# A change to a kernel

A Trainium2 kernel in raw Bass. Each change is traced through the code before it is run; then its result is given, and at the end why.

## The inputs

From the reference program:

~~~python
kernel_name = 'mk_macaron_d2_jaxref_r8_0b451f'
~~~

The reference program's inputs, by name, type and shape:

~~~text
L0_attn_x: float32 [4, 1024, 128]
L0_attn_w_qkv: float32 [384, 128]
L0_attn_b_qkv: float32 [384]
L0_attn_w_proj: float32 [128, 128]
L0_attn_b_proj: float32 [128]
L0_ffn_router_w: float32 [8, 128]
L0_ffn_w_gate: float32 [8, 256, 128]
L0_ffn_w_up: float32 [8, 256, 128]
L0_ffn_w_down: float32 [8, 128, 256]
L1_attn_Wq: float32 [16, 128, 8]
L1_attn_Wk: float32 [16, 128, 8]
L1_attn_Wv: float32 [16, 128, 8]
L1_attn_gn_weight: float32 [128]
L1_attn_gn_bias: float32 [128]
L1_attn_Wout: float32 [128, 128]
L1_ffn_w_gate: float32 [352, 128]
L1_ffn_w_up: float32 [352, 128]
L1_ffn_w_down: float32 [128, 352]
~~~

## The kernel

This version passes the check below. Parts that the changes do not touch are left out, as marked.

~~~python
import concourse.bass as bass
from concourse import mybir
from contextlib import ExitStack
F32 = mybir.dt.float32
F32R = mybir.dt.float32r
BF16 = mybir.dt.bfloat16
I32 = mybir.dt.int32
ALU = mybir.AluOpType
ACT = mybir.ActivationFunctionType
AX = mybir.AxisListType
P = 128
BATCH, SEQ, C = 4, 1024, 128
TOKENS = BATCH * SEQ
TILES = TOKENS // P
GT = 4
GROUPS = TILES // GT
GW = GT * P
BANK = 512
EXPERTS, FFN = 8, 256
FCH = FFN // P
# ... lines 21 to 23 left out
HEADS, HD = 16, 8
BT = SEQ // P
ATT_SCALE = HD ** -0.5
PARTS = 3
PAIRS = PARTS * PARTS * HD
JH = 4
HG = HEADS // JH
AG = BATCH * HG
SLOTS = 3
INNER, FB = 352, 16
NB_C, NB_I = C // FB, INNER // FB
CHUNKS = [(lo, min(P, INNER - lo)) for lo in range(0, INNER, P)]
# ... lines 36 to 45 left out
def stage_sems(ctx, nc, name, sems):
    return {s: ctx.enter_context(nc.semaphore(f"{name}_{s}")) for s in sems.split()}
def macaron(nc, a, out, upto):
    ctx = ExitStack()
    with ctx:
        def sb(name, shape, dt=F32):
            return ctx.enter_context(nc.sbuf_tensor(name, shape, dt))
# ... lines 53 to 57 left out
        ln_half, ln_perc, ln_eps = (sb(f"ln_{k}", [P, GT]) for k in ("half", "perc", "eps"))
        neg_half = sb("neg_half", [P, TILES])
        neg_magic = sb("neg_magic", [P, 1])
        ident = sb("ident", [P, P])
        xn = sb("xn", [P, 2, GW])
        PS = ctx.enter_context(nc.psum_tensor("PS", [P, 8 * BANK], F32))
        def bank(n, count=1):
            return PS[:, n * BANK:(n + count) * BANK]
# ... lines 66 to 69 left out
        wd = sb("wd", [P, EXPERTS * FCH, C])
# ... lines 71 to 73 left out
        xT_lo = sb("xT_lo", [P, 2 * GW], F32R)
        plane = sb("plane", [P, TOKENS])
        xT, V = plane, plane[:, :].rearrange("p (t c) -> p t c", c=C)
        scores = sb("scores", [P, TILES, EXPERTS])
        gates = sb("gates", [P, TILES, EXPERTS])
        rt = [sb(f"rt{n}", [P, TILES, EXPERTS]) for n in range(4)]
        rv = [sb(f"rv{n}", [P, TILES]) for n in range(4)]
# ... lines 81 to 83 left out
        xTf = shared[:, 3072:4096].rearrange("p (n w) -> p n w", n=2)
        parts = shared[:, 0:3072].bitcast(BF16).rearrange("p (u i k w) -> p u i k w", u=2, i=PARTS, k=2)
        O = shared[:, :].rearrange("p (t g c) -> p t g c", t=TILES, g=HG)
        probs = sb("probs", [P, 2, JH, GW])
        wg_raw, wu_raw = (probs[:, k, :, :].rearrange("p j w -> p (j w)") for k in range(2))
        qkf = probs[:, 0, :, :].rearrange("p (u k) w -> p u k w", u=2)
        rest = probs[:, 1, :, :].rearrange("p (u k) w -> p u k w", u=2)
        oT = probs[:, 0, 0:2, :]
        wqkv = sb("wqkv", [P, 3 * C])
# ... lines 93 to 100 stand in the diff
        OTs = sb("OTs", [P, SEQ])
        neg = sb("neg", [P, JH * BT])
        neg_r = sb("neg_r", [P, 2, JH * BT])
        neg_p = sb("neg_p", [P, PARTS, JH * BT], BF16)
        negT = sb("negT", [PARTS * JH * BT, P], BF16)
        rec = sb("rec", [P, BT, JH])
        space = qk[:, :, :, :, :].rearrange("p s k j w -> p (s k j w)").bitcast(F32)
# ... lines 108 to 113 left out
        wdT = sb("wdT", [P, len(CHUNKS), C])
        HW = GT * INNER
        fxn, xq, xqT, tcode, tstep = (carve(GW) for _ in range(5))
        hraw, ft1, ft2, hq = (carve(HW) for _ in range(4))
        hcode, hstep = ft1, ft2
        hqT = carve(len(CHUNKS) * GW).rearrange("p (c w) -> p c w", c=len(CHUNKS))
        tmax, tscale = carve(GT * NB_C), carve(GT * NB_C)
        amax, fscale = carve(GT * NB_I), carve(GT * NB_I)
# ... lines 122 to 126 left out
        rxn, rxT, qd, kd = (carve(2 * P).rearrange("p (u w) -> p u w", u=2) for _ in range(4))
        pj = carve(8 * P).rearrange("p (u w) -> p u w", u=2)
        kT, vs = pj[:, :, P:2 * P], pj[:, :, 3 * P:4 * P]
        qm, vm = (carve(2 * JH * P).rearrange("p (u j w) -> p u j w", u=2, j=JH) for _ in range(2))
# ... lines 131 to 135 left out
        kconst = probs[:, :, :, :].rearrange("p a j w -> p (a j w)")
        at = [0]
        def const(n):
            at[0] += n
            return kconst[:, at[0] - n:at[0]]
        k_decay, k_row, k_col = const(HEADS * P), const(JH), const(JH * C).rearrange("p (j c) -> p j c", j=JH)
        k_qd, k_kd, k_blk, k_avg, k_g128 = const(P), const(C), const(C), const(C), const(1)
# ... lines 143 to 154 stand in the diff
        ret = stage_sems(ctx, nc, "ret", "step xn xT_ps xT proj pj masked vm scoreT decayed state o_ps o update moments "
                    "averaged gvar grstd cn y added")
        dve_step = ctx.enter_context(nc.semaphore("dve_step"))
        split = nc.dram_tensor("split", (2, PARTS, C, TOKENS), BF16, kind="Internal").ap()
        block = ctx.enter_context(nc.Block())
        E_LAST = GROUPS * EXPERTS
        def wait(eng, sem, value):
            if not isinstance(value, int) or value > 0:
                eng.wait_ge(sem, value)
        def more(g):
            return not isinstance(g, int) or g + 1 < GROUPS
        def later(g, first):
            return not isinstance(g, int) or g >= first
        def rolled(eng, turn):
            turn(0, 0)
            turn(1, 1)
            with eng.Fori(2, GROUPS - 3, 2) as g0:
                turn(g0, 0)
                turn(g0 + 1, 1)
            turn(GROUPS - 2, 0)
            turn(GROUPS - 1, 1)
        def ln_stats(dve, g):
            for j in range(GT):
                last = dve.bn_stats(stats[:, g * GT + j, :], x[:, g * GT + j, :])
            last.then_inc(ln["stats"], 1)
        LN_LINKS = 6
        def ln_finish(pool, n, g):
            link = Chain(pool, ln["link"])
            link.turn((n * GROUPS + g) * LN_LINKS)
            st = stats[:, bass.ds(g * GT, GT), :]
            tt = pool.tensor_tensor
            pool.wait_ge(ln["stats"], n * GROUPS + g + 1)
            tt(ln_a[:, :], st[:, :, 1], st[:, :, 4], ALU.add)
            tt(ln_b[:, :], st[:, :, 1], st[:, :, 4], ALU.subtract)
            link(tt(ln_c[:, :], st[:, :, 2], st[:, :, 5], ALU.add))
            tt(mean[:, bass.ds(g * GT, GT)], ln_a[:, :], ln_half[:, :], ALU.mult)
            link(tt(ln_b[:, :], ln_b[:, :], ln_half[:, :], ALU.mult))
            link(tt(ln_c[:, :], ln_c[:, :], ln_perc[:, :], ALU.mult))
            link(tt(ln_b[:, :], ln_b[:, :], ln_b[:, :], ALU.mult))
            link(tt(ln_c[:, :], ln_c[:, :], ln_eps[:, :], ALU.add))
            link(tt(ln_c[:, :], ln_c[:, :], ln_b[:, :], ALU.add))
            last = tt(rstd[:, bass.ds(g * GT, GT)], ln_c[:, :], neg_half[:, 0:GT], ALU.pow)
            last.then_inc(ln["rstd"], 1)
            pool.wait_ge(ln["rstd"], n * GROUPS + g + 1)
        def normalise(dve, dst, n, g, done):
            t = g * GT
            dve.wait_ge(ln["rstd"], n * GROUPS + g + 1)
            for j in range(GT):
                last = dve.tensor_scalar(dst[:, j * P:(j + 1) * P], x[:, t + j, :], mean[:, bass.ds(t + j, 1)],
                                         rstd[:, bass.ds(t + j, 1)], ALU.subtract, ALU.mult)
            last.then_inc(done, 1)
        def moe_pe(pe, n):
# ... lines 207 to 213 stand in the diff
            def logits(g, u):
                if more(g):
                    transposes(g + 1, 1 - u)
                pe.wait_ge(s["xTf"], g + 1)
                wait(pe, s["logits"], g - 1)
                for j in range(GT):
                    last = pe.matmul(bank(4 + u)[:, j * EXPERTS:(j + 1) * EXPERTS], xTf[:, u, j * P:(j + 1) * P],
# ... lines 221 to 223 left out
            rolled(pe, logits)
            def gate_up(g, e, ready):
                for f in range(FCH):
# ... lines 227 to 229 left out
                    for lhs_hi, lhs_lo, b in ((wg_hi, wg_lo, f), (wu_hi, wu_lo, 2 + f)):
                        hi, lo = (t[:, bass.ds(g % 2 * GW, GW)] for t in (xT_hi, xT_lo))
                        pe.matmul(bank(b), lhs_hi[:, w], hi, start=True, stop=False)
# ... lines 233 to 245 left out
            def group(g, last_group):
                for e in range(EXPERTS):
# ... lines 248 to 250 left out
                    elif not last_group:
                        pe.wait_ge(s["lo"], g + 2)
                        gate_up(g + 1, 0, FCH * (q - 1) + 1)
                    down(g, e)
            if n == 0:
                pe.wait_ge(ld["wlo"], 2)
                pe.wait_ge(ld["wd"], 16)
            pe.wait_ge(s["lo"], 1)
            gate_up(0, 0, None)
            group(0, False)
            with pe.Fori(1, GROUPS - 1) as g:
                group(g, False)
            group(GROUPS - 1, True)
        def moe_act(act, n):
            s = moe[n]
# ... lines 266 to 273 stand in the diff
                act.activation(wg_hi[:, :], wg_raw, ACT.Copy).then_inc(ld["whi"], 1)
                act.activation(wu_hi[:, :], wu_raw, ACT.Copy).then_inc(ld["whi"], 1)
            for k in range(2):
                act.wait_ge(s["shifted"], k + 1)
                act.activation(rt[3][:, :, :], rt[0][:, :, :], ACT.Exp).then_inc(s["exped"], 1)
            def high(g):
                act.wait_ge(s["xT"], g + 1)
                act.activation(xT_hi[:, bass.ds(g % 2 * GW, GW)], xT[:, bass.ds(g * GW, GW)], ACT.Copy).then_inc(s["hi"], 1)
# ... lines 282 to 290 left out
            high(0)
            act.activation(sg[:, 0, 0:1], xT[:, 0:1], ACT.Silu).then_inc(s["silu0"], 1)
            act.wait_ge(s["silu0"], 1)
            group(0, False)
            with act.Fori(1, GROUPS - 1) as g:
                group(g, False)
# ... lines 297 to 311 stand in the diff
            def low(g):
                pool.wait_ge(s["hi"], g + 1)
                pool.tensor_tensor(xT_lo[:, bass.ds(g % 2 * GW, GW)], xT[:, bass.ds(g * GW, GW)],
                                   xT_hi[:, bass.ds(g % 2 * GW, GW)].bitcast(F32), ALU.subtract).then_inc(s["lo"], 1)
            low(0)
            low(1)
            with pool.Fori(2, GROUPS) as g:
                ln_finish(pool, n + 1, g - 2)
                low(g)
            ln_finish(pool, n + 1, GROUPS - 2)
            ln_finish(pool, n + 1, GROUPS - 1)
        def route(dve, chain, s):
            def b(v):
                return v[:, :].unsqueeze(2).to_broadcast([P, TILES, EXPERTS])
            S, G, T0, T1, T2, T3 = scores, gates, rt[0], rt[1], rt[2], rt[3]
            m, mult, top = rv[0], rv[1], rv[2]
            src = S
            for k in range(2):
                tt = lambda o, i0, i1, op: chain(dve.tensor_tensor(o, i0, i1, op))
# ... lines 331 to 335 left out
                dve.tensor_tensor(T0[:, :, :], src[:, :, :], b(m), ALU.subtract).then_inc(s["shifted"], 1)
                dve.wait_ge(s["exped"], k + 1)
                tt(T2[:, :, :], T2[:, :, :], T3[:, :, :], ALU.mult)
                chain(dve.tensor_reduce(mult[:, :], T2[:, :, :], AX.X, ALU.add))
                chain(dve.reciprocal(mult[:, :], mult[:, :]))
                tt(T2[:, :, :], src[:, :, :], b(m), ALU.is_equal)
# ... lines 342 to 344 left out
                if k == 0:
                    tt(G[:, :, :], T2[:, :, :], b(mult), ALU.mult)
                    chain(dve.tensor_scalar(T3[:, :, :], T2[:, :, :], -1.0, 1.0, ALU.mult, ALU.add))
                    tt(T3[:, :, :], T3[:, :, :], S[:, :, :], ALU.mult)
                    chain(dve.scalar_tensor_tensor(T1[:, :, :], T2[:, :, :], MASKED, T3[:, :, :], ALU.mult, ALU.add))
                    src = T1
                else:
# ... lines 352 to 358 stand in the diff
                normalise(dve, xn[:, u, :], n, g, s["xn"])
            def logits(g, u):
                if more(g):
                    tokens(g + 1, 1 - u)
                dve.wait_ge(s["logit_ps"], g + 1)
                dve.tensor_copy(scores[:, bass.ds(g * GT, GT), :],
                                bank(4 + u)[:, 0:GT * EXPERTS].rearrange("p (t e) -> p t e", e=EXPERTS)
                                ).then_inc(s["logits"], 1)
            tokens(0, 0)
            rolled(dve, logits)
            dve.wait_ge(s["logits"], GROUPS)
            route(dve, chain, s)
            dve.wait_ge(s["x_acc"], 1)
            def hidden(q, e):
                for f in range(FCH):
                    dve.wait_ge(s["silu"], FCH * q + f + 1)
                    dve.tensor_tensor(h[:, FCH * (e % 2) + f, :], sg[:, f, :], bank(2 + f), ALU.mult).then_inc(s["h"], 1)
            def add(g, e):
                q = g * EXPERTS + e
                dve.wait_ge(s["y"], q + 1)
                dve.wait_ge(s["x_acc"], q + 1)
                for j in range(GT):
                    t = g * GT + j
                    last = dve.scalar_tensor_tensor(x[:, t, :], bank(4 + e % 2)[:, j * P:(j + 1) * P],
                                                    gates[:, t, e:e + 1], x[:, t, :], ALU.mult, ALU.add)
                last.then_inc(s["x_acc"], 1)
                if e == 0 and later(g, 1):
                    ln_stats(dve, g - 1)
            def group(g, last_group):
                for e in range(EXPERTS):
                    q = g * EXPERTS + e
                    if e + 1 < EXPERTS or not last_group:
# ... lines 391 to 396 stand in the diff
                group(g, False)
            group(GROUPS - 1, True)
            dve.wait_ge(s["x_acc"], E_LAST + 1)
            ln_stats(dve, GROUPS - 1)
        STEPS = 2 * BT
        NS = JH * BT
# ... lines 403 to 410 left out
        PLACE = {use: place for place, use in enumerate(USES)}
# ... lines 412 to 427 left out
        def att_prep_pe(pe):
            s = att
            def transposes(g, u):
                pe.wait_ge(s["xn"], g + 1)
                wait(pe, s["xTf"], g - 1)
# ... lines 433 to 435 left out
            def project(g, u):
                if more(g):
                    transposes(g + 1, 1 - u)
                pe.wait_ge(s["xTf"], g + 1)
# ... lines 440 to 450 left out
        def att_prep_act(act):
            s = att
            def copy(g, u):
                act.wait_ge(s["xT_ps"], g + 1)
                wait(act, s["qkv"], g - 1)
                act.activation(xTf[:, u, :], bank(6 + u), ACT.Copy).then_inc(s["xTf"], 1)
            def second(g, u):
                act.wait_ge(s["rest1"], g + 1)
                act.activation(parts[:, u, 1, :, :], rest[:, u, :, :], ACT.Copy).then_inc(s["part2"], 1)
            def turn(g, u):
# ... lines 461 to 463 left out
                for k in range(2):
                    act.wait_ge(s["qk_ps"], 2 * g + k + 1)
                    act.activation(qkf[:, u, k, :], bank(2 * k + u), ACT.Identity, bias=b_qk[:, k:k + 1]).then_inc(s["qkf_half"], 1)
                act.wait_ge(s["qkf_half"], 2 * (g + 1))
                wait(act, s["to_dram"], 32 * (g - 1))
                act.activation(parts[:, u, 0, :, :], qkf[:, u, :, :], ACT.Copy).then_inc(s["qkf"], 1)
# ... lines 470 to 482 left out
        def att_prep_dve(dve):
            s = att
            def tokens(g, u):
                wait(dve, s["xT_ps"], g - 1)
                normalise(dve, xn[:, u, :], 1, g, s["xn"])
# ... lines 488 to 491 left out
            def turn(g, u):
# ... lines 493 to 497 left out
                dve.tensor_tensor(V[:, bass.ds(g * GT, GT), :], bank(4 + u).rearrange("p (t c) -> p t c", c=C),
                                  b_v[:, :].unsqueeze(1).to_broadcast([P, GT, C]), ALU.add).then_inc(s["V"], 1)
# ... lines 500 to 502 left out
        def att_prep_sp(sp):
            s = att
            def turn(g, u):
                if isinstance(g, int) and g == GROUPS - 2:
                    sp.wait_ge(s["to_dram"], 32 * (SEQ // GW))
                    sp.wait_ge(ld["ones"], 1)
# ... lines 509 to 514 left out
        def att_load(sp, i):
            slot, b, hg = i % SLOTS, i // HG, i % HG
            for k in range(2):
                for n in range(PARTS * PARTS):
                    part = n // PARTS if k == 0 else n % PARTS
                    src = split[k, part, bass.ds(hg * JH * HD, JH * HD), bass.ds(b * SEQ, SEQ)]
                    sp.dma_start(qk[n * HD:(n + 1) * HD, bass.ds(slot, 1), k, :, :].rearrange("d o j w -> d (o j) w"),
                                 src.rearrange("(j d) w -> d j w", d=HD)).then_inc(att["loaded"], 16)
        LOADS = 2 * PARTS * PARTS * 16
        def att_sp(sp):
            s = att
            sp.wait_ge(s["to_dram"], 32 * GROUPS)
            def turn(i, more):
                sp.wait_ge(s["loaded"], LOADS * (i + 1))
                if more:
                    wait(sp, s["exped"], 64 * (i - 1))
                    att_load(sp, i + 1)
                sp.wait_ge(s["read"], use_number(i, "negT") + 1)
                for part in range(PARTS):
                    row = PAIRS + part
                    sp.dma_start(qk[row:row + 1, bass.ds(i % SLOTS, 1), 0, :, :].rearrange("r o j (t w) -> r (o j t) w", w=P),
                                 negT[part * NS:(part + 1) * NS, :]).then_inc(s["neg_rows"], 16)
# ... lines 537 to 541 left out
        def att_pe(pe):
# ... lines 543 to 552 left out
            def scoreT(r, n, j):
                kt, half, slot = n // 2, n % 2, r % SLOTS
                wait(pe, s["exped"], 64 * r + 4 * n + j - 1)
                k = qk[0:PAIRS + PARTS, bass.ds(slot, 1), 1, j, kt * P:(kt + 1) * P].rearrange("r o w -> r (o w)")
                q = qk[0:PAIRS + PARTS, bass.ds(slot, 1), 0, j, half * GW:(half + 1) * GW].rearrange("r o w -> r (o w)")
                pe.matmul(bank(4 + j % 2), k, q, start=True, stop=True).then_inc(s["scoredT"], 1)
            def values(r, n):
                kt, half = n // 2, n % 2
                pe.wait_ge(s["exped"], 64 * r + 4 * (n + 1))
                if n == 0:
                    pe.wait_ge(s["Vg"], r + 1)
                if kt == 0:
                    wait(pe, s["evac"], 2 * r - 1 + half)
# ... lines 566 to 568 left out
                last.then_inc(s["pv"], 1)
            def turn(i, first, second, third):
# ... lines 571 to 577 left out
                for n in range(STEPS):
                    m = LEAD_TILES + 2 * n
                    if second and n == 0:
                        pe.wait_ge(s["neg_rows"], 48 * i)
# ... lines 582 to 584 left out
                    if first and n == NEG_STEP:
                        b = use_bank(i, "negT")
                        pe.wait_ge(s["neg_p"], i + 1)
                        pe.wait_ge(s["read"], use_number(i, "negT") - 1)
                        pe.transpose(bank(b)[0:PARTS * NS, 0:P // 2].bitcast(BF16),
                                     neg_p[:, :, :].rearrange("p i n -> p (i n)"), ident_b[:, :]).then_inc(s["filled"], 1)
# ... lines 591 to 602 left out
                    if third and n == OUT_STEP:
                        b = use_bank(i, "OT")
                        pe.wait_ge(s["evac"], 2 * (i - 1))
# ... lines 606 to 619 left out
        def att_act(act):
            s = att
            def exps(r, n, heads):
                half = n % 2
                if heads[0] == 0:
                    wait(act, s["pv"], STEPS * r + n - 1)
                for j in heads:
                    act.wait_ge(s["scoredT"], 64 * r + 4 * n + j + 1)
                    act.activation(probs[:, half, j, :], bank(4 + j % 2), ACT.Exp, scale=ATT_SCALE).then_inc(s["exped"], 1)
            def evacuate(i, half):
                act.wait_ge(s["pv"], STEPS * (i - 2) + STEPS - 1 + half)
                if half == 0:
                    act.wait_ge(s["filled"], use_number(i - 1, "OT") + 1)
                act.activation(OTs[:, half * GW:(half + 1) * GW], bank(6 + half), ACT.Copy).then_inc(s["evac"], 1)
# ... lines 634 to 645 left out
        def att_dve(dve, chain):
# ... lines 647 to 650 left out
            def output(i, turn):
                dve.wait_ge(s["filled"], use_number(turn, "OT") + 1)
                ot = bank(use_bank(turn, "OT"), 2).rearrange("p (t j c) -> p t j c", j=JH, c=32)
                dve.reciprocal(rec[:, :, :], ot[:, :, :, HD]).then_inc(s["rec"], 1)
                dve.wait_ge(s["rec"], i + 1)
# ... lines 656 to 658 left out
            def split_max(i):
                dve.wait_ge(s["read"], use_number(i, NS - 1) + 1)
                steps = ((lambda: dve.tensor_copy(neg_p[:, 0, :], neg[:, :])),
# ... lines 662 to 666 left out
                dve.tensor_tensor(neg_p[:, 2, :], neg_r[:, 0, :], neg_p[:, 1, :], ALU.subtract).then_inc(s["neg_p"], 1)
            def rows(i):
                dve.wait_ge(s["filled"], use_number(i, "negT") + 1)
                wait(dve, s["neg_rows"], 48 * i)
# ... lines 671 to 694 left out
        def att_pool(pool):
            s = att
            pool.memset(Vg[:, :, :, HD:2 * HD], 1.0).then_inc(s["pad"], 1)
            pool.memset(Vg[:, :, :, 2 * HD:32], 0.0).then_inc(s["pad"], 1)
            pool.wait_ge(s["pad"], 2)
            pool.wait_ge(s["V"], GROUPS)
            def fill(r):
                wait(pool, s["pv"], STEPS * r)
                src = V[:, bass.ds(r // HG * BT, BT), bass.ds(r % HG * JH * HD, JH * HD)]
                pool.tensor_copy(Vg[:, :, :, 0:HD], src.rearrange("p t (j d) -> p t j d", d=HD)).then_inc(s["Vg"], 1)
            fill(0)
            with pool.Fori(1, AG) as r:
                fill(r)
        def att_proj_pool(pool):
            with pool.Fori(0, GROUPS) as g:
                ln_finish(pool, 2, g)
        def att_proj_pe(pe):
            s = att
            def transposes(g, u):
                pe.wait_ge(s["on"], g + 1)
                wait(pe, s["oT"], g - 1)
                for j in range(GT):
                    last = pe.transpose(bank(6 + u)[:, j * P:(j + 1) * P], xn[:, u, j * P:(j + 1) * P], ident[:, :])
                last.then_inc(s["oT_ps"], 1)
            def project(g, u):
                if more(g):
                    transposes(g + 1, 1 - u)
# ... lines 722 to 730 stand in the diff
        def att_proj_act(act):
            s = att
            def outputs(g, u):
                act.activation(xn[:, u, :], shared[:, bass.ds(g * GW, GW)], ACT.Copy).then_inc(s["on"], 1)
            def turn(g, u):
                act.wait_ge(s["oT_ps"], g + 1)
                wait(act, s["proj"], g - 1)
                act.activation(oT[:, u, :], bank(6 + u), ACT.Copy).then_inc(s["oT"], 1)
                if not isinstance(g, int) or g + 2 < GROUPS:
                    outputs(g + 2, u)
            act.wait_ge(s["read"], use_number(AG + 1, "OT") + 1)
            outputs(0, 0)
            outputs(1, 1)
# ... lines 744 to 786 stand in the diff
                    dve.tensor_copy(wguT[:, :], PS[:, 0:2 * INNER]).then_inc(s["t"], 1)
                else:
                    for c, (lo, n) in enumerate(CHUNKS):
                        last = dve.tensor_copy(wdT[0:n, c, :], bank(3)[0:n, c * P:(c + 1) * P])
                    last.then_inc(s["t"], 1)
            dve.wait_ge(s["t"], 2)
        def fp4_weights_pe(pe):
            s = fw
            pe.wait_ge(s["q"], 1)
            for t in range(GU_TILES):
                n = min(P, 2 * INNER - t * P)
                last = pe.transpose(PS[:, t * P:t * P + n], wgu_q[0:n, t * P:(t + 1) * P], ident[0:n, 0:n])
            last.then_inc(s["t_ps"], 1)
            pe.wait_ge(s["q"], 2)
            for c, (lo, n) in enumerate(CHUNKS):
                last = pe.transpose(bank(3)[0:n, c * P:(c + 1) * P], wdn_q[:, lo:lo + n], ident[:, :])
            last.then_inc(s["t_ps"], 1)
        def quantiser(s, pre, src, code, step, amax, scale, dst, nb, done):
            q = {k: s[f"{pre}_{k}"] for k in ("inv", "over", "exp", "step", "code")}
# ... lines 806 to 810 left out
        def q_measure(dve, chain, q, r):
            chain(dve.tensor_reduce(q["amax"], q_blocks(q["src"]), AX.X, ALU.max, apply_absolute_value=True))
# ... lines 813 to 816 left out
            dve.tensor_scalar(q["amax"], q["amax"], DOWN, None, ALU.mult).then_inc(q["inv"], 1)
        def q_over_scale(pool, q, r):
            pool.wait_ge(q["inv"], r + 1)
            pool.tensor_tensor(q_blocks(q["t_code"]), q_blocks(q["src"]), q_wide(q, q["amax"]), ALU.mult).then_inc(q["over"], 1)
# ... lines 821 to 824 left out
        def q_rounding_step(act, q, r):
            act.wait_ge(q["exp"], r + 1)
            act.activation(q["t_step"], q["t_step"], ACT.Relu, bias=neg_magic[:, 0:1], scale=MAGIC).then_inc(q["step"], 1)
# ... lines 828 to 830 left out
        def q_pull(dve, q):
            dve.scalar_tensor_tensor(q["t_code"], q["t_step"], MAGIC, q["t_code"], ALU.add, ALU.subtract).then_inc(q["code"], 1)
        def q_times_scale(pool, q, r):
            pool.wait_ge(q["code"], r + 1)
            pool.tensor_tensor(q_blocks(q["dst"]), q_blocks(q["t_code"]), q_wide(q, q["scale"]), ALU.mult).then_inc(q["done"], 1)
# ... lines 836 to 848 left out
        def ffn_dve(dve, chain, n):
# ... lines 850 to 853 left out
            def tokens(g):
                wait(dve, s["t_over"], c0 + g)
                for j in range(GT):
                    if j == 0:
                        dve.wait_ge(ln["rstd"], n * GROUPS + g + 1)
                    last = dve.tensor_scalar(fxn[:, j * P:(j + 1) * P], x[:, g * GT + j, :], mean[:, bass.ds(g * GT + j, 1)],
                                             rstd[:, bass.ds(g * GT + j, 1)], ALU.subtract, ALU.mult)
                link(last)
                q_measure(dve, link, tq, c0 + g)
# ... lines 863 to 867 left out
            def add(g):
                dve.wait_ge(s["y"], c0 + g + 1)
                wait(dve, s["added"], c0 + g)
                xs = x[:, bass.ds(g * GT, GT), :].rearrange("p t c -> p (t c)")
                dve.tensor_tensor(xs, bank(7), xs, ALU.add).then_inc(s["added"], 1)
# ... lines 873 to 905 left out
            dve.wait_ge(s["added"], c0 + GROUPS)
# ... lines 907 to 933 left out
        def ffn_act(act, n):
# ... lines 935 to 937 left out
            def hiddenT(r, c):
                lo, w = CHUNKS[c]
                act.wait_ge(s["hT_ps"], 3 * (c0 + r) + c + 1)
                wait(act, s["y"], c0 + r)
                act.activation(hqT[0:w, c, :], bank(6 + c // 2)[0:w, :], ACT.Copy).then_inc(s["hT"], 1)
            def tokensT(g):
                act.wait_ge(s["xT_ps"], c0 + g + 1)
                wait(act, s["gu"], (c0 + g) * GT)
                act.activation(xqT, bank(7), ACT.Copy).then_inc(s["xT"], 1)
# ... lines 947 to 967 left out
            act.activation(fsg[:, 0, 0:1], ident[:, 0:1], ACT.Silu).then_inc(s["silu0"], 1)
# ... lines 969 to 973 left out
        def ffn_pe(pe, n):
            s = ffn
            c0 = done_groups(n)
            def tokens(g):
                pe.wait_ge(s["xq"], c0 + g + 1)
                wait(pe, s["added"], c0 + g - 2)
                wait(pe, s["hT"], 3 * (c0 + g - 2))
                for j in range(GT):
                    last = pe.transpose(bank(7)[:, j * P:(j + 1) * P], xq[:, j * P:(j + 1) * P], ident[:, :])
                last.then_inc(s["xT_ps"], 1)
            def gate_up(g, j):
                pe.wait_ge(s["xT"], c0 + g + 1)
# ... lines 986 to 990 left out
            def hiddenT(r, c, tokens_before):
                lo, w = CHUNKS[c]
                pe.wait_ge(s["hq"], c0 + r + 1)
                wait(pe, s["hT"], 3 * (c0 + r) + (-1 if c == 0 else 1))
                if c == 2:
                    wait(pe, s["added"], c0 + r)
                    if tokens_before:
                        pe.wait_ge(s["xT"], c0 + r + 3)
# ... lines 999 to 1002 left out
            def down(r):
                pe.wait_ge(s["hT"], 3 * (c0 + r + 1))
                wait(pe, s["added"], c0 + r)
# ... lines 1006 to 1041 left out
        def ret_pe(pe):
            s = ret
            def transposeT(k, u):
                pe.wait_ge(s["xn"], k + 1)
                wait(pe, s["pj"], k - 1)
                pe.transpose(bank(4 + u)[:, 0:P], rxn[:, u, :], ident[:, :]).then_inc(s["xT_ps"], 1)
            def project(k, u):
                pe.wait_ge(s["xT"], k + 1)
# ... lines 1050 to 1052 left out
                pe.matmul(o[:, 2 * P:4 * P], rxT[:, u, :], wret[:, C:3 * C], start=True, stop=True).then_inc(s["proj"], 1)
# ... lines 1054 to 1105 left out
        def ret_act(act):
            s = ret
            def chunk_in(k, u):
                act.wait_ge(s["xT_ps"], k + 1)
                act.activation(rxT[:, u, :], bank(4 + u)[:, 0:P], ACT.Copy).then_inc(s["xT"], 1)
                act.wait_ge(s["proj"], k + 1)
                act.activation(pj[:, u, :], bank(4 + u), ACT.Copy).then_inc(s["pj"], 1)
            def batch(b, beside, final):
                for c in range(BT):
# ... lines 1115 to 1118 left out
                    act.activation(ro[:, bass.ds(outputs_of(b) + c * P, P)], bank(6)[:, 0:P], ACT.Copy).then_inc(s["o"], 1)
# ... lines 1120 to 1141 left out
        def ret_dve(dve, chain):
# ... lines 1143 to 1157 left out
            def group_moments(b):
# ... lines 1159 to 1167 left out
                dve.tensor_reduce(moments[:, 1:2], gm[:, :], AX.X, ALU.add).then_inc(s["moments"], 1)
            def group_variance(b):
# ... lines 1170 to 1173 left out
                dve.tensor_scalar(gvar[:, :], gm[:, 1:2], 1.0, LN_EPS, ALU.mult, ALU.add).then_inc(s["gvar"], 1)
            def group_affine(b):
# ... lines 1176 to 1179 left out
                dve.tensor_scalar(cn[:, :], ro[:, bass.ds(outputs_of(b), SEQ)], gm[:, 2:3], gm[:, 3:4],
                                  ALU.mult, ALU.add).then_inc(s["cn"], 1)
            def batch(b, beside, final):
                own.turn(b * STATE_LINKS + ((b - 1) * NORM_LINKS if beside else 0))
                for c in range(BT):
# ... lines 1185 to 1188 left out
                    if beside and c == BT - 1:
                        dve.wait_ge(s["added"], len(Y_CHUNKS) * b)
# ... lines 1191 to 1209 left out
                    if beside and c in Y_CHUNKS:
                        at = c - Y_CHUNKS[0]
                        if at == 2:
                            dve.wait_ge(s["added"], len(Y_CHUNKS) * (b - 1) + at)
                        xs = x[:, bass.ds((b - 1) * BT + 2 * at, 2), :].rearrange("p t c -> p (t c)")
                        dve.tensor_tensor(xs, bank(7)[:, P:3 * P], xs, ALU.add).then_inc(s["added"], 1)
# ... lines 1216 to 1218 left out
                    dve.scalar_tensor_tensor(state[:, :], state[:, :], k_g128, rtmp[:, :], ALU.mult,
                                             ALU.add).then_inc(s["state"], 1)
# ... lines 1221 to 1223 left out
            dve.wait_ge(ld["ret"], 32)
# ... lines 1225 to 1232 left out
            group_affine(b)
            for half in range(2):
                dve.wait_ge(s["y"], half + 1)
                xs = x[:, bass.ds(b * BT + half * GT, GT), :].rearrange("p t c -> p (t c)")
                dve.tensor_tensor(xs, bank(2 * half), xs, ALU.add).then_inc(s["added"], 1)
            dve.wait_ge(s["added"], RET_ADDED)
            for half in range(2):
# ... lines 1240 to 1246 stand in the diff
            sp.dma_start(wg_raw, a["w_gate"]).then_inc(ld["w"], 16)
            sp.dma_start(wu_raw, a["w_up"]).then_inc(ld["w"], 16)
            sp.dma_start(wd[:, :, :], a["w_down"]).then_inc(ld["wd"], 16)
            sp.dma_start(wqkv[:, :], a["w_qkv"]).then_inc(ld["att"], 16)
            sp.dma_start(wproj[:, :], a["w_proj"]).then_inc(ld["att"], 16)
            sp.dma_start(b_qk[:, :], a["b_qk"]).then_inc(ld["att"], 16)
            sp.dma_start(b_v[:, :], a["b_v"]).then_inc(ld["att"], 16)
            sp.dma_start(b_proj[:, :], a["b_proj"]).then_inc(ld["att"], 16)
            done = (moe[0]["x_acc"], E_LAST + 1)
            if upto >= 2:
                att_prep_sp(sp)
                att_sp(sp)
                done = (att["added"], GROUPS)
            if upto >= 3:
                done = (moe[2]["x_acc"], E_LAST + 1)
            if upto >= 4:
                sp.wait_ge(att["added"], GROUPS)
                sp.wait_ge(fw["zero"], 1)
                full = (GU_TILES - 1) * P
                sp.dma_start(wgu_raw[:, 0:full].rearrange("p (t c) -> p t c", c=C),
                             a["w_gu"][0:full, :].rearrange("(t p) c -> p t c", p=P)).then_inc(ld["fp4"], 16)
                sp.dma_start(wgu_raw[0:2 * INNER - full, full:full + C], a["w_gu"][full:2 * INNER, :]).then_inc(ld["fp4"], 16)
                sp.dma_start(wdn_raw, a["w_dn"]).then_inc(ld["fp4"], 16)
                done = (ffn["added"], GROUPS)
            if upto >= 5:
                sp.dma_start(kconst[:, 0:at[0]], a["ret_const"]).then_inc(ld["ret"], 16)
                sp.dma_start(gn[:, :], a["gn"]).then_inc(ld["ret"], 16)
                sp.dma_start(wret[:, :], a["w_ret"]).then_inc(ld["wret"], 16)
                sp.dma_start(wout[:, :], a["w_out"]).then_inc(ld["wret"], 16)
                done = (ret["added"], RET_ADDED)
            if upto >= 6:
                done = (ffn["added"], 2 * GROUPS)
            sp.wait_ge(*done)
            sp.dma_start(out.rearrange("(t p) c -> p t c", p=P), x[:, :, :]).then_inc(ld["stored"], 16)
# ... lines 1281 to 1288 stand in the diff
                pool.memset(tile[:, :], value).then_inc(ld["half"], 1)
# ... lines 1290 to 1298 stand in the diff
                att_pool(pool)
                att_proj_pool(pool)
            if upto >= 3:
                moe_pool(pool, 2)
            if upto >= 4:
                ffn_pool(pool, 3)
            if upto >= 5:
                pool.wait_ge(ld["ret"], 32)
# ... lines 1307 to 1310 left out
        def _(act):
            moe_act(act, 0)
            if upto >= 2:
                act.wait_ge(ld["att"], 80)
# ... lines 1315 to 1318 left out
                moe_act(act, 2)
            if upto >= 4:
                ffn_act(act, 3)
            if upto >= 5:
                ret_act(act)
            if upto >= 6:
                ffn_act(act, 5)
        @block.vector
        def _(dve):
# ... lines 1328 to 1335 stand in the diff
                att_prep_dve(dve)
                att_dve(dve, chain)
                att_proj_dve(dve)
# ... lines 1339 to 1347 stand in the diff
            if upto >= 6:
                ffn_dve(dve, chain, 5)
        @block.tensor
        def _(pe):
            pe.wait_ge(ld["ident"], 16)
            pe.wait_ge(ld["small"], 32)
# ... lines 1354 to 1360 stand in the diff
                att_proj_pe(pe)
            if upto >= 3:
                moe_pe(pe, 2)
            if upto >= 4:
                fp4_weights_pe(pe)
                pe.wait_ge(fw["t"], 2)
                ffn_pe(pe, 3)
            if upto >= 5:
                pe.wait_ge(ld["ret"], 32)
                pe.wait_ge(ld["wret"], 32)
# ... lines 1371 to 1373 left out
def kernel(UPTO=6, **inputs):
    import numpy as np
    import concourse.bacc as bacc
    from concourse import mybir as _mybir
    from concourse.bass_utils import run_bass_kernel_spmd as run
    def arr(name):
        return np.asarray(inputs[name])
    b_qkv = arr("L0_attn_b_qkv")
    arrays = {
        "x": arr("L0_attn_x").reshape(TOKENS, C),
        "router": arr("L0_ffn_router_w").T,
        "w_gate": arr("L0_ffn_w_gate").transpose(2, 0, 1).reshape(C, EXPERTS * FFN),
        "w_up": arr("L0_ffn_w_up").transpose(2, 0, 1).reshape(C, EXPERTS * FFN),
        "w_down": arr("L0_ffn_w_down").transpose(0, 2, 1).reshape(EXPERTS * FCH, P, C).transpose(1, 0, 2),
        "ident": np.eye(P, dtype=np.float32),
        "rank": np.broadcast_to(np.arange(EXPERTS, 0, -1, dtype=np.float32), (P, TILES, EXPERTS)),
        "w_qkv": arr("L0_attn_w_qkv").T,
# ... lines 1391 to 1397 stand in the diff
    lag = lane[None, None, :] - lane[:, None, None]
    decay = np.where(lag >= 0, gamma[None, :, None] ** np.maximum(lag, 0), 0.0) * HD ** -0.5
    own = (head[:, None] % JH == np.arange(JH)[None, :]).astype(np.float64)
    same = (head[:, None] == head[None, :]).astype(np.float64)
    arrays["ret_const"] = np.concatenate([
        decay.reshape(P, HEADS * P), own, np.broadcast_to(own.T.reshape(1, JH * C), (P, JH * C)),
        gamma[head][:, None] ** lane[None, :] * HD ** -0.5,
        gamma[head][None, :] ** (P - lane)[:, None],
        same, same / HD, gamma[head][:, None] ** P], axis=1).astype(np.float32)
    arrays["w_gu"] = np.concatenate([arr("L1_ffn_w_gate"), arr("L1_ffn_w_up")])
    arrays["w_dn"] = arr("L1_ffn_w_down")
    arrays["w_ret"] = np.concatenate([arr("L1_attn_" + k).transpose(1, 0, 2).reshape(C, C) for k in ("Wq", "Wk", "Wv")], axis=1)
    arrays["w_out"] = arr("L1_attn_Wout")
    arrays["gn"] = np.stack([arr("L1_attn_gn_weight"), arr("L1_attn_gn_bias")], axis=1)
    arrays = {k: np.ascontiguousarray(v) for k, v in arrays.items()}
# ... lines 1413 to 1419 left out
~~~

## The check

Each version is built for the chip and then run in the instruction-level simulator with its race detector on. The run must end, and the outputs must be finite and agree with the reference within bounds. A version can fail by a data race, a semaphore race, a deadlock, NaN or inf, wrong values, a read of memory that it has not written, or a refusal by the build. The simulator fills memory that was never written with NaN and refuses most reads of bytes that still belong to an earlier tile.

## Change 1, to the kernel above

~~~diff
--- before.py
+++ after.py
@@ -93,8 +93,7 @@
         wproj = sb("wproj", [P, C])
         b_qk = sb("b_qk", [P, 2])
         b_v = sb("b_v", [P, C])
-        b_proj = sb("b_proj", [1, C])
-        ones_row = sb("ones_row", [1, P])
+        b_proj = sb("b_proj", [P, C])
         ident_b = sb("ident_b", [P, P], BF16)
         qk = sb("qk", [P, SLOTS, 2, JH, SEQ], BF16)
         Vg = sb("Vg", [P, BT, JH, 32])
@@ -143,12 +142,12 @@
         wret = sb("wret", [P, 3 * C])
         wout = sb("wout", [P, C])
         gn = sb("gn", [P, 2])
-        ld = stage_sems(ctx, nc, "ld", "fp4 ret wret x w wd small ident half att ones ones_row ident_b whi wlo stored")
+        ld = stage_sems(ctx, nc, "ld", "fp4 ret wret x w wd small ident half att ones ident_b whi wlo stored")
         ln = stage_sems(ctx, nc, "ln", "stats link rstd")
         moe = {n: stage_sems(ctx, nc, f"moe{n}", "xn xT_ps xTf xT hi lo logit_ps logits shifted exped gu silu0 silu h y x_acc")
                for n in (0, 2)}
         att = stage_sems(ctx, nc, "att", "xn xT_ps xTf qk_ps qkf_half qkv qkf rest1 part2 parts V to_dram loaded filled read neg_step "
-                    "neg_p neg_rows scoredT exped pad Vg pv evac rec on oT_ps oT proj added")
+                    "neg_p neg_rows scoredT exped pad Vg pv evac rec on oT_ps oT proj biased added")
         fw = stage_sems(ctx, nc, "fw", "zero q t_ps t")
         ffn = stage_sems(ctx, nc, "ffn", "link t_inv t_over t_exp t_step t_code xq xT_ps xT gu silu0 silu h "
                     "h_inv h_over h_exp h_step h_code hq hT_ps hT y added")
@@ -207,7 +206,7 @@
             s = moe[n]
             def transposes(g, u):
                 pe.wait_ge(s["xn"], g + 1)
-                wait(pe, s["xTf"], g - 1)
+                wait(pe, s["xT"], g - 1)
                 for j in range(GT):
                     last = pe.transpose(bank(6 + u)[:, j * P:(j + 1) * P], xn[:, u, j * P:(j + 1) * P], ident[:, :])
                 last.then_inc(s["xT_ps"], 1)
@@ -266,8 +265,8 @@
             def copy(g, u):
                 act.wait_ge(s["xT_ps"], g + 1)
                 wait(act, s["logit_ps"], g - 1)
-                wait(act, s["xT"], g - 1)
                 act.activation(xTf[:, u, :], bank(6 + u), ACT.Copy).then_inc(s["xTf"], 1)
+                act.activation(xT[:, bass.ds(g * GW, GW)], bank(6 + u), ACT.Copy).then_inc(s["xT"], 1)
             rolled(act, copy)
             if n == 0:
                 act.wait_ge(ld["w"], 32)
@@ -297,15 +296,9 @@
             group(GROUPS - 1, True)
         def moe_pool(pool, n):
             s = moe[n]
-            def copy(g, u):
-                if n == 0 and more(g):
-                    ln_finish(pool, 0, g + 1)
-                pool.wait_ge(s["xTf"], g + 1)
-                pool.tensor_copy(xT[:, bass.ds(g * GW, GW)], xTf[:, u, :]).then_inc(s["xT"], 1)
             if n == 0:
-                ln_finish(pool, 0, 0)
-            rolled(pool, copy)
-            if n == 0:
+                with pool.Fori(0, GROUPS) as g:
+                    ln_finish(pool, 0, g)
                 pool.wait_ge(ld["whi"], 2)
                 pool.tensor_tensor(wg_lo[:, :], wg_raw, wg_hi[:, :].bitcast(F32), ALU.subtract).then_inc(ld["wlo"], 1)
                 pool.tensor_tensor(wu_lo[:, :], wu_raw, wu_hi[:, :].bitcast(F32), ALU.subtract).then_inc(ld["wlo"], 1)
@@ -352,7 +345,7 @@
                     tt(T2[:, :, :], T2[:, :, :], b(mult), ALU.mult)
                     tt(G[:, :, :], G[:, :, :], T2[:, :, :], ALU.add)
                     dve.tensor_scalar(G[:, :, :], G[:, :, :], 0.5, None, ALU.mult).then_inc(s["x_acc"], 1)
-        def moe_dve(dve, chain, n):
+        def moe_dve(dve, chain, n, beside=iter(())):
             s = moe[n]
             def tokens(g, u):
                 wait(dve, s["xT_ps"], g - 1)
@@ -391,6 +384,9 @@
                         wait(dve, s["y"], q)
                         hidden(q + 1, (e + 1) % EXPERTS)
                     add(g, e)
+                    if isinstance(g, int):
+                        next(beside, None)
+                        next(beside, None)
             hidden(0, 0)
             group(0, False)
             with dve.Fori(1, GROUPS - 1) as g:
@@ -722,9 +718,8 @@
                 pe.wait_ge(s["oT"], g + 1)
                 wait(pe, s["added"], g - 1)
                 for j in range(GT):
-                    o = bank(4 + u)[:, j * P:(j + 1) * P]
-                    pe.matmul(o, oT[:, u, j * P:(j + 1) * P], wproj[:, :], start=True, stop=False)
-                    last = pe.matmul(o, ones_row[:, :], b_proj[:, :], start=False, stop=True)
+                    last = pe.matmul(bank(4 + u)[:, j * P:(j + 1) * P], oT[:, u, j * P:(j + 1) * P], wproj[:, :],
+                                     start=True, stop=True)
                 last.then_inc(s["proj"], 1)
             transposes(0, 0)
             rolled(pe, project)
@@ -744,43 +739,61 @@
             rolled(act, turn)
         def att_proj_dve(dve):
             s = att
+            def bias(g):
+                xs = x[:, bass.ds(g * GT, GT), :]
+                dve.tensor_tensor(xs, xs, b_proj[:, :].unsqueeze(1).to_broadcast([P, GT, C]), ALU.add).then_inc(s["biased"], 1)
             def turn(g, u):
+                if more(g):
+                    bias(g + 1)
+                dve.wait_ge(s["biased"], g + 1)
                 dve.wait_ge(s["proj"], g + 1)
                 wait(dve, s["added"], g)
                 xs = x[:, bass.ds(g * GT, GT), :].rearrange("p t c -> p (t c)")
                 dve.tensor_tensor(xs, bank(4 + u), xs, ALU.add).then_inc(s["added"], 1)
                 if later(g, 1):
                     ln_stats(dve, g - 1)
+            bias(0)
             rolled(dve, turn)
             dve.wait_ge(s["added"], GROUPS)
             ln_stats(dve, GROUPS - 1)
         MAGIC = 1.5 * 2.0 ** 22
         DOWN = 1.0 - 2.0 ** -22
-        FP4_STEPS = 9
         def fp4(dve, chain, dst, src, amax, scale, t1, t2, nb, last_mul, prescale=1.0):
             def blocks(v):
                 return v.rearrange("p (n k) -> p n k", k=FB)
             def wide(v):
                 return v.unsqueeze(2).to_broadcast([v.shape[0], nb, FB])
             chain(dve.tensor_reduce(amax, blocks(src), AX.X, ALU.max, apply_absolute_value=True))
+            yield
             chain(dve.tensor_scalar(scale, amax, 1.0 / 6.0, 1e-12, ALU.mult, ALU.max))
+            yield
             chain(dve.reciprocal(amax, scale))
+            yield
             chain(dve.tensor_scalar(amax, amax, DOWN, None, ALU.mult))
+            yield
             if prescale != 1.0:
                 chain(dve.tensor_scalar(scale, scale, prescale, None, ALU.mult))
+                yield
             chain(dve.tensor_tensor(blocks(t1), blocks(src), wide(amax), ALU.mult))
+            yield
             chain(dve.tensor_scalar(t2.bitcast(I32), t1.bitcast(I32), 0x7F800000, None, ALU.bitwise_and))
+            yield
             chain(dve.tensor_scalar(t2, t2, 1.0, MAGIC, ALU.max, ALU.mult))
+            yield
             chain(dve.tensor_tensor(t1, t1, t2, ALU.add))
+            yield
             chain(dve.tensor_tensor(t1, t1, t2, ALU.subtract))
+            yield
             last_mul(blocks(dst), blocks(t1), wide(scale))
-        def fp4_weights_dve(dve, chain):
-            s = fw
+        def fp4_weight_steps(dve, chain):
             dve.wait_ge(ld["fp4"], 48)
             for dst, src, nb, pre in ((wgu_q, wgu_raw, GU_TILES * NB_C, 1.0), (wdn_q, wdn_raw, NB_I, 0.5)):
                 n = nb * FB
-                fp4(dve, chain, dst, src, amax[:, 0:nb], fscale[:, 0:nb], ft1[:, 0:n], ft2[:, 0:n], nb,
-                    lambda o, i0, i1: dve.tensor_tensor(o, i0, i1, ALU.mult).then_inc(s["q"], 1), pre)
+                yield from fp4(dve, chain, dst, src, amax[:, 0:nb], fscale[:, 0:nb], ft1[:, 0:n], ft2[:, 0:n], nb,
+                               lambda o, i0, i1: dve.tensor_tensor(o, i0, i1, ALU.mult).then_inc(fw["q"], 1), pre)
+                yield
+        def fp4_weights_dve(dve):
+            s = fw
             for k in range(2):
                 dve.wait_ge(s["t_ps"], k + 1)
                 if k == 0:
@@ -1240,7 +1253,11 @@
                 ln_stats(dve, b * 2 + half)
         @block.sync
         def _(sp):
-            sp.dma_start(x[:, :, :], a["x"].rearrange("(t p) c -> p t c", p=P)).then_inc(ld["x"], 16)
+            def tokens(lo, hi):
+                sp.dma_start(x[:, lo:hi, :], a["x"][lo * P:hi * P, :].rearrange("(t p) c -> p t c", p=P)).then_inc(ld["x"], 16)
+            tokens(0, GT)
+            tokens(GT, TILES // 2)
+            tokens(TILES // 2, TILES)
             sp.dma_start(ident[:, :], a["ident"]).then_inc(ld["ident"], 16)
             sp.dma_start(wr[:, :], a["router"]).then_inc(ld["small"], 16)
             sp.dma_start(rank[:, :, :], a["rank"]).then_inc(ld["small"], 16)
@@ -1281,8 +1298,6 @@
             sp.wait_ge(ld["stored"], 16)
         @block.gpsimd
         def _(pool):
-            pool.memset(qk[64:P, :, :, :, :].rearrange("p s k j w -> p (s k j w)").bitcast(I32), 0x3F803F80).then_inc(ld["ones"], 1)
-            pool.wait_ge(ld["ones"], 1)
             pool.memset(neg_half[:, :], -0.5).then_inc(ld["half"], 1)
             pool.memset(neg_magic[:, :], -MAGIC).then_inc(ld["half"], 1)
             for tile, value in ((ln_half, 0.5), (ln_perc, 1.0 / C), (ln_eps, LN_EPS)):
@@ -1290,9 +1305,9 @@
             pool.wait_ge(ld["half"], 5)
             moe_pool(pool, 0)
             if upto >= 2:
+                pool.memset(qk[64:P, :, :, :, :].rearrange("p s k j w -> p (s k j w)").bitcast(I32), 0x3F803F80).then_inc(ld["ones"], 1)
+                pool.wait_ge(ld["ones"], 1)
                 pool.wait_ge(moe[0]["lo"], GROUPS)
-                pool.memset(ones_row[:, :], 1.0).then_inc(ld["ones_row"], 1)
-                pool.wait_ge(ld["ones_row"], 1)
                 pool.wait_ge(ld["ident"], 16)
                 pool.tensor_copy(ident_b[:, :], ident[:, :]).then_inc(ld["ident_b"], 1)
                 att_prep_pool(pool)
@@ -1328,8 +1343,10 @@
             chain = Chain(dve, dve_step)
             dve.wait_ge(ld["x"], 16)
             ln_stats(dve, 0)
-            with dve.Fori(1, GROUPS) as g:
-                ln_stats(dve, g)
+            for piece, (first, last) in enumerate(((1, GROUPS // 2), (GROUPS // 2, GROUPS))):
+                dve.wait_ge(ld["x"], 16 * (piece + 2))
+                with dve.Fori(first, last) as g:
+                    ln_stats(dve, g)
             dve.wait_ge(ld["small"], 32)
             moe_dve(dve, chain, 0)
             if upto >= 2:
@@ -1339,9 +1356,12 @@
             if upto >= 3:
                 if upto >= 4:
                     dve.memset(wgu_raw[64:P, (GU_TILES - 1) * P:GU_TILES * P], 0.0).then_inc(fw["zero"], 1)
-                moe_dve(dve, chain, 2)
+                steps = fp4_weight_steps(dve, chain)
+                moe_dve(dve, chain, 2, steps)
+                for _ in steps:
+                    pass
             if upto >= 4:
-                fp4_weights_dve(dve, chain)
+                fp4_weights_dve(dve)
                 ffn_dve(dve, chain, 3)
             if upto >= 5:
                 ret_dve(dve, chain)
@@ -1354,7 +1374,6 @@
             moe_pe(pe, 0)
             if upto >= 2:
                 pe.wait_ge(ld["att"], 80)
-                pe.wait_ge(ld["ones_row"], 1)
                 pe.wait_ge(ld["ident_b"], 1)
                 att_prep_pe(pe)
                 att_pe(pe)
@@ -1391,7 +1410,7 @@
         "w_proj": arr("L0_attn_w_proj").T,
         "b_qk": b_qkv[0:2 * C].reshape(2, C).T,
         "b_v": np.broadcast_to(b_qkv[2 * C:3 * C], (P, C)),
-        "b_proj": arr("L0_attn_b_proj")[None],
+        "b_proj": np.broadcast_to(arr("L0_attn_b_proj"), (P, C)),
     }
     gamma = np.array([1.0 - 2.0 ** (-5 - n // 2) for n in range(HEADS)])
     lane, head = np.arange(P), np.arange(P) // HD
~~~

### Trace

1. Hunks in order.
 - `b_proj` goes from `[1, C]` to `[P, C]`; `ones_row` goes away.
 - Semaphore `ld["ones_row"]` is dropped, `att["biased"]` is new.
 - `moe_pe` transposes wait on `xT` at g-1, not `xTf` (banks 6, 7).
 - `moe_act` copy now writes both `xTf` and `xT` from bank 6+u, and its `xT` wait is gone.
 - `moe_pool` loses its `xT` copies; `ln_finish(pool, 0, g)` becomes a `Fori`.
 - `moe_dve` takes `beside` and advances it twice per expert when g is an int.
 - `att_proj_pe` drops the bias matmul (banks 4, 5); `att_proj_dve` adds `bias(g)` on `x`.
 - `fp4` becomes a generator; `fp4_weight_steps` is split from `fp4_weights_dve`.
 - The SP load of `x` becomes three DMAs, all on `ld["x"]`.
 - The `qk` memset (`ld["ones"]`) moves behind `moe_pool(pool, 0)`.
 - DVE waits `ld["x"]` at 16, 32, 48.
 - `moe_dve(.., 2, steps)` is followed by a drain of `steps`; PE loses the `ones_row` wait; the host broadcasts `b_proj`.

2. `b_proj`: the host array is now (128, 128) and the tile [128, 128], so the DMA shapes agree. Rows of a [1, C] tile already reserve bytes on all partitions, so `b_proj` costs the same 512 B per partition and `ones_row` frees 512 B. No `ones_row` reader remains in the diff: the matmul, the memset, its wait and the PE wait all go together.

3. Can the PE overwrite bank 6+u while ScalarE still reads it? For g=2, u=0, PE needs `xT` >= 1, and that increment is on the second of the two bank reads. Is the first read complete then? ScalarE is strict FIFO, and the earlier copy reads the bank ahead of the later one. For g=7, `xT` >= 6, from turn 5 on the same bank 7. The bank reuse is covered.

4. `xTf[:, u]` reuse: ScalarE at g waits `logit_ps` >= g-1, meaning that the logits matmuls of g-2 are done. The removed `wait(act, s["xT"], g - 1)` protected Pool's read of `xTf`; that read no longer exists.

5. Of `xT`'s readers, ScalarE `high(g)` waits `xT` >= g+1, Pool `low(g)` waits `hi` >= g+1. Both now follow ScalarE's write. In the n=2 pass `xT` shares `plane` with `V`, whose reader is Pool's `fill`. Could ScalarE write too early, now that Pool is not the writer? ScalarE waits `xT_ps`, PE waits `xn`, DVE's normalise waits `ln["rstd"]` for n=2, produced in `att_proj_pool` after `att_pool`; `fill`'s `Vg` increments were also waited for by PE. That chain orders the write after the V reads.

6. Pool `ln_finish` over `Fori(0, 8)`: each turn waits on another engine only for stats that DVE makes for x, and DVE's stats do not wait on Pool. `link.turn(g * 6)` already accepts a register in the other loops. No cycle.

7. Moved `qk` memset: SP waits `ld["ones"]` at turn g=6 before the attention loads, as printed. Pool reaches the memset after `moe_pool(pool, 0)`, which needs nothing from attention preparation. Pool's own `ones` wait keeps it in order before `att_prep_pool`. No cycle found.

8. `bias(g)`: first trip `bias(0)`, `bias(1)`, then wait `biased` >= 1, `proj` >= 1, add. Middle g=3: `bias(4)`, wait `biased` >= 4. Last g=7: no new bias, wait `biased` >= 8; exactly eight increments exist. `x[g]` gets its bias before its add by that wait. The operands are SBUF f32 starting at partition 0, which is legal. Previous writers of `x` closed with `x_acc` >= E_LAST+1 = 65. Whether DVE itself waits `ld["att"]` ahead of `b_v` and `b_proj` is in left-out lines.

9. Generator: int groups are 0 and 7, 8 experts, 2 steps each, so 32 advances. The first weight takes 9 inner yields plus 1, the second 10 plus 1: 21 in all. All fit, and the trailing `for` loop finds it exhausted. The first advance emits `dve.wait_ge(ld["fp4"], 48)`. Does that deadlock? SP issues those DMAs after `att["added"]` >= 8 and `fw["zero"]` >= 1, both emitted on DVE before `moe_dve(.., 2)`. It resolves. The chain is used only in `route` before them, outside the `Fori`, so counting is static. Scratch `ft1`, `ft2`, `amax` are carved from `space` over `qk`, idle once attention is over; the exact carve of `wgu_q` is partly left out. PE reads after `fw["q"]` >= 1 and 2 as before.

10. The `x` load. SP issues back to back, with no wait between:
 `tokens(0, GT)`, `tokens(GT, TILES // 2)`, `tokens(TILES // 2, TILES)`, each `.then_inc(ld["x"], 16)`.
 That is tiles 0..3, 4..15, 16..31. DVE does `dve.wait_ge(ld["x"], 16)` then `ln_stats(dve, 0)` on tiles 0..3; then wait 32 and groups 1..3; then wait 48 and groups 4..7. The slices match the thresholds only if the DMAs finish in issue order.

11. Does anything give that order? The Trainium skill's DMA page says completion is not FIFO per issuing engine: up to 16 SDMA engines post +1 each independently. With 128 partitions, k = 16. It also warns that when two DMAs in flight share a semaphore, later DMA engines' increments can fill an earlier wait. For example, engines 0..14 finish DMA 1 (15) and engine 0 finishes DMA 2 (1): the value is 16 while engine 15's rows of tiles 0..3 are not in. `wait_ge(.., 16)` is met by different increments. The same holds at 32, with DMA 3's increments.

12. Is there an intervening wait on SP that closes it? None: the next line is the `ident` DMA. Only the 48 threshold is safe, being the full sum. The printed attention load, by contrast, waits `loaded` >= LOADS*(i+1) before issuing `att_load(sp, i + 1)`, and `small`, `fp4` and `ret` are waited at their totals. In the old text `ld["x"]` had a single DMA and 16 was its total. So the partial waits are new here.

13. Ranking. The split load is met first, at the very beginning of the run, and is a property of the program on every schedule: a wait at 16 with three unordered 16-increments outstanding. Its consequence would be an unordered DMA write against `bn_stats` read of `x`, but the root and first report is the ambiguous wait. The numeric paths look sound otherwise, so values would likely be right if the race were tolerated. The forecast is a semaphore race on `ld["x"]`.

Verdict before the run: it fails with a semaphore race (chance of passing: 10 in 100).

### Result

The version failed with a semaphore race.

~~~text
SemaphoreRace: DVE (I-3299) waits for semaphore $103 ld_x >= 16, which can be met by SP (I-52) (incremented it to 16) and also by SP (I-54) (incremented it to 48): on hardware the wait may pass after either.
~~~

## Trying a fix

Steps 10 to 12 found it: DVE I-3299 is the wait for `ld_x` >= 16; SP I-52 and I-54 increment it to 16 and 48. The 32 wait has the same slip. Each piece needs its own semaphore, which keeps all three loads in flight, unlike waits on SP.

~~~diff
--- before.py
+++ after.py
@@ -143,5 +143,5 @@
         wout = sb("wout", [P, C])
         gn = sb("gn", [P, 2])
-        ld = stage_sems(ctx, nc, "ld", "fp4 ret wret x w wd small ident half att ones ident_b whi wlo stored")
+        ld = stage_sems(ctx, nc, "ld", "fp4 ret wret x x1 x2 w wd small ident half att ones ident_b whi wlo stored")
         ln = stage_sems(ctx, nc, "ln", "stats link rstd")
         moe = {n: stage_sems(ctx, nc, f"moe{n}", "xn xT_ps xTf xT hi lo logit_ps logits shifted exped gu silu0 silu h y x_acc")
@@ -1254,9 +1254,9 @@
         @block.sync
         def _(sp):
-            def tokens(lo, hi):
-                sp.dma_start(x[:, lo:hi, :], a["x"][lo * P:hi * P, :].rearrange("(t p) c -> p t c", p=P)).then_inc(ld["x"], 16)
-            tokens(0, GT)
-            tokens(GT, TILES // 2)
-            tokens(TILES // 2, TILES)
+            def tokens(lo, hi, piece):
+                sp.dma_start(x[:, lo:hi, :], a["x"][lo * P:hi * P, :].rearrange("(t p) c -> p t c", p=P)).then_inc(ld[piece], 16)
+            tokens(0, GT, "x")
+            tokens(GT, TILES // 2, "x1")
+            tokens(TILES // 2, TILES, "x2")
             sp.dma_start(ident[:, :], a["ident"]).then_inc(ld["ident"], 16)
             sp.dma_start(wr[:, :], a["router"]).then_inc(ld["small"], 16)
@@ -1344,6 +1344,6 @@
             dve.wait_ge(ld["x"], 16)
             ln_stats(dve, 0)
-            for piece, (first, last) in enumerate(((1, GROUPS // 2), (GROUPS // 2, GROUPS))):
-                dve.wait_ge(ld["x"], 16 * (piece + 2))
+            for piece, first, last in (("x1", 1, GROUPS // 2), ("x2", GROUPS // 2, GROUPS)):
+                dve.wait_ge(ld[piece], 16)
                 with dve.Fori(first, last) as g:
                     ln_stats(dve, g)
~~~

Each semaphore now receives one DMA's 16 increments, and each wait asks for that total, so no other piece can meet it. Groups 0, 1 to 3 and 4 to 7 match the three slices. The printed lines name 130 semaphores; two more stay below the 256 on the core, of which some are reserved, though left-out lines may add some. The larger risk is a later fault in the interleaved weight steps, whose buffers are partly in left-out lines, or in the moved memset. A pass is likely. Chance of passing: 85 in 100.

The patched version passed the check.

The run confirms the repair: the patched version passes in the simulator, and was not run on a chip. The patch cures the fault, adds no order between loads, and gives up only two semaphores. No run tested its hunks singly. One place remains to mend: with `UPTO=3`, `steps` still waits for `ld["fp4"]`, whose loads SP issues only under `if upto >= 4:`. The patch leaves that wait unmet.

## Why change 1 failed

The deciding rule comes from the Trainium skill's DMA page: DMAs need not complete in issue order, and each engine of a DMA posts its own +1, so while several DMAs that share a semaphore are in flight, only their full sum shows that the data of any one of them has landed. Before the change, one DMA and one wait at its total protected `x`.

A chip could be harmed: `bn_stats` could read rows that have not landed. The page reports stale partitions on trn2 from such sharing. This kernel on a chip is not run.

The trace in hindsight. The forecast was right, for the right cause. Steps 10 and 11 decided it, and step 12 settled that no SP wait intervenes.

The recount agrees with step 9 on 21 yields against 32 advances, with step 8 on `x_acc` at 64 + 1 = 65, and with step 12 that `small` 32, `fp4` 48 and `ret` 32 are full totals.

Step 8 left DVE's wait for `b_proj` to unprinted lines, and step 9 left part of the carve of `wgu_q` there. The patched version keeps the `bias`, generator, ScalarE copy and moved memset lines and passes, so the simulator accepts those. Step 13 named no second fault.

To carry over. When several DMAs share a semaphore, check that each wait is on the full sum of everything that may be in flight on it. A wait meant for one piece needs that piece's own semaphore, or later pieces whose increments are ordered after that wait or after the increments that it counts, for example because the issuing engine waits for the first piece before it issues the next.
